# A change to a kernel

A Trainium2 kernel in raw Bass. Each change is traced through the code before it is run; then its result is given, and at the end why.

## The inputs

From the reference program:

~~~python
kernel_name = 'mk_vit_tower_d2_tok_img768_r4_dcd939'
~~~

The reference program's inputs, by name, type and shape:

~~~text
x: float32 [8, 3, 128, 128]
L0_tok_W: float32 [192, 768]
L0_tok_b: float32 [192]
L0_attn_w_inp: float32 [1, 192, 576]
L0_attn_b_inp: float32 [576]
L0_attn_w_out: float32 [1, 192, 192]
L0_attn_b_out: float32 [192]
L0_attn_omega: float32 [16, 16]
L0_ffn_Wg: float32 [192, 4]
L0_ffn_bg: float32 [4]
L0_ffn_Wge: float32 [4, 192, 8]
L0_ffn_bge: float32 [4, 8]
L0_ffn_W1: float32 [32, 192, 768]
L0_ffn_b1: float32 [32, 768]
L0_ffn_W2: float32 [32, 768, 192]
L0_ffn_b2: float32 [32, 192]
L1_attn_Wq: float32 [192, 192]
L1_attn_bq: float32 [192]
L1_attn_Wk: float32 [192, 192]
L1_attn_bk: float32 [192]
L1_attn_Wv: float32 [192, 192]
L1_attn_bv: float32 [192]
L1_attn_Wo: float32 [192, 192]
L1_attn_bo: float32 [192]
L1_ffn_gate_weight: float32 [8, 192]
L1_ffn_gate_bias: float32 [8]
L1_ffn_w1: float32 [8, 128, 192]
L1_ffn_w2: float32 [8, 192, 128]
L1_ffn_w3: float32 [8, 128, 192]
L1_ffn_sw1: float32 [128, 192]
L1_ffn_sw2: float32 [192, 128]
L1_ffn_sw3: float32 [128, 192]
~~~

## The kernel

This version passes the check below. Parts that the changes do not touch are left out, as marked.

~~~python
from contextlib import ExitStack, nullcontext
import numpy as np
import concourse.bass as bass
from concourse import mybir
F32 = mybir.dt.float32
I32 = mybir.dt.int32
U32 = mybir.dt.uint32
ALU = mybir.AluOpType
ACT = mybir.ActivationFunctionType
X = mybir.AxisListType.X
P = 128
NIMG, NCH, IMG, PATCH = 8, 3, 128, 16
SIDE = IMG // PATCH
SEQ = SIDE * SIDE
TOK = NIMG * SEQ
NT = TOK // P
IPT = P // SEQ
D = 192
DA, DB = P, D - P
PD = NCH * PATCH * PATCH
KP = PD // P
H, HD = 12, 16
HPAD = 32
HG = P // HPAD
HB = H // HG
NPAIR = H // 2
VW = HD + 1
LN_EPS = 1e-5
RFM_EPS = 1e-6
G, EG = 4, 8
NE = G * EG
HID = 768
KH = HID // P
PICKS = 4
NOV = (TOK * PICKS) // P - 1
SLOTS = (NE + NOV) * P
XW = D + DB
XR = XW + 1
RING = 4
ROUNDS = NE // RING
OV_ROUNDS = -(-NOV // RING)
OVPAD = (OV_ROUNDS + 1) * RING
E1, INTER = 8, 128
N1 = E1 + 1
BIG = 1.0e30
BANK = 512
CONST = {}
# ... lines 48 to 53 left out
NCONST = _at
def shape_constants():
    c = np.zeros((P, NCONST), np.float32)
    def put(name, a):
        c[:, CONST[name][0]:CONST[name][1]] = a
# ... lines 59 to 80 left out
def vit_tower(nc, dram, consts, out, dbg=None):
    es = ExitStack()
    with es:
        def sb(name, shape, dt=F32):
            return es.enter_context(nc.sbuf_tensor(name, shape, dt))
        def sem(name):
            return es.enter_context(nc.semaphore(name))
        x_slots = nc.dram_tensor("x_slots", ((NE + OVPAD) * P, XR), F32).ap()
        y_picks = nc.dram_tensor("y_picks", (PICKS * TOK + P, D), F32).ap()
        cst = sb("cst", [P, NCONST])
        def const(name, rows=P, cols=None):
            a, b = CONST[name]
            return cst[0:rows, a:(b if cols is None else a + cols)]
# ... lines 94 to 110 left out
        xnT = sb("xnT", [P, 2, TOK])
        wqkv0 = sb("wqkv0", [P, 2, 3 * D])
        bqk0 = sb("bqk0", [P, 3])
        bv = [sb(f"bv{a}", [P, D // 2]) for a in range(2)]
        wo = [sb(f"wo{a}", [P, 2, D]) for a in range(2)]
        bo = [sb(f"bo{a}", [P, D]) for a in range(2)]
        omega8 = sb("omega8", [HD, P // HD, HD])
        omega_bd = sb("omega_bd", [P, P])
        wqkv1 = sb("wqkv1", [P, 2, 3 * D])
# ... lines 120 to 135 left out
        attT = sb("attT", [P, NT, 2, P])
        wroute = sb("wroute", [P, 2, G + NE])
# ... lines 138 to 179 left out
        gate_rows, gate_wT, gate_b = empty_row[0:E1, 0:XW], sb("gate_wT", [P, 2, E1]), sb("gate_b", [P, E1])
        score, biased = sb("score", [P, NT, E1]), sb("biased", [P, NT, E1])
# ... lines 182 to 187 left out
        ps = es.enter_context(nc.psum_tensor("ps", [P, 8, BANK], F32))
        x_in_dma = [sem(f"x_in_dma{c}") for c in range(NCH)]
        wtok_dma, ident_dma, const_dma, attn0_dma, attn1_dma = sem("wtok_dma"), sem("ident_dma"), sem("const_dma"), sem("attn0_dma"), sem("attn1_dma")
        pads_zeroed = sem("pads_zeroed")
        x_by_col_ready = [sem(f"x_by_col_ready{c}") for c in range(NCH)]
        wtokT_mm, wtokT_sb = sem("wtokT_mm"), sem("wtokT_sb")
        patches_mm, patches_act, patches_dve = sem("patches_mm"), sem("patches_act"), sem("patches_dve")
# ... lines 195 to 197 left out
        xn_ready, xnT_mm, xnT_sb = sem("xn_ready"), sem("xnT_mm"), sem("xnT_sb")
        omega_mm, omega_sb = sem("omega_mm"), sem("omega_sb")
        qkT0_mm, qkT0_sb = sem("qkT0_mm"), sem("qkT0_sb")
        v_mm, v_sb = sem("v_mm"), sem("v_sb")
        qk_mm, feat_centred, feat_exp, qk_pad_ready = sem("qk_mm"), sem("feat_centred"), sem("feat_exp"), sem("qk_pad_ready")
        rope_sum = sem("rope_sum")
        qk_padT_mm, qk_padT_sb = sem("qk_padT_mm"), sem("qk_padT_sb")
# ... lines 205 to 207 left out
        route_dma, empty_dma, empty_ready = sem("route_dma"), sem("empty_dma"), sem("empty_ready")
# ... lines 209 to 222 left out
        gate_mm, score_ready = sem("gate_mm"), sem("score_ready")
# ... lines 224 to 226 left out
        ident = const("ident")
        def number_of_ov_tiles(engine):
            engine.wait_ge(tile_info_ready, TILE_INFO)
            return engine.value_load(ov_tiles[0:1, 0:1], min_val=0, max_val=NOV)
        def where_tile(engine, tiles, ov_round, step):
            if ov_round is None or (isinstance(ov_round, int) and ov_round * RING + step < 0):
                return nullcontext()
            return engine.If(tiles > ov_round * RING + step)
        def rounds(engine, tiles, body):
            body(0, None, True)
            with engine.Fori(1, ROUNDS - 1) as i:
                body(i, None, False)
            body(ROUNDS - 1, -1, False)
            with engine.Fori(0, OV_ROUNDS) as r:
                with engine.If(tiles > r * RING):
                    body(r + ROUNDS, r, False)
                engine.nop()
        NATTN = 8
        def load_columns(q, dst, src, done):
            q.dma_start(dst[:, 0, :], src[0:DA, :]).then_inc(done, 16)
            q.dma_start(dst[0:DB, 1, :], src[DA:D, :]).then_inc(done, 16)
        def load_bv(q, dst, src, done):
            s = src.rearrange("(j p d) -> p j d", p=2, d=HD)
            for par in range(2):
                q.dma_start(dst[par * SEQ:(par + 1) * SEQ, :].rearrange("p (j d) -> p j d", d=HD),
                            s[par:par + 1].to_broadcast([SEQ, NPAIR, HD])).then_inc(done, 16)
        def load_row(q, dst, src, done):
            q.dma_start(dst[:, :], src.unsqueeze(0).to_broadcast([P, src.shape[0]])).then_inc(done, 16)
        def patch_job(copy, n):
            c, part = n // 2, n % 2
            dst = patchesT[:, 2 * c:2 * c + 2, :].rearrange("p k (s w) -> p k s w", w=SIDE)[:, :, :, part * 4:part * 4 + 4]
            src = ps[:, PATCH_BANK[n], :].rearrange("p (w k s) -> p k s w", w=4, k=2)
            return copy(dst, src)
        def regroup_channel(copy, c):
            return copy(x_by_col[:, c].rearrange("p w (r q) -> p w r q", q=PATCH),
                        x_in[:, c, :].rearrange("p (r w q) -> p w r q", w=SIDE, q=PATCH))
        block = es.enter_context(nc.Block())
        @block.sync
        def _(sp):
            xv = dram["x"].rearrange("b c (hp hh r) w -> c hh b hp (r w)", hp=SIDE, hh=2)
            for c in range(NCH):
                for hh in range(2):
                    sp.dma_start(x_in[hh * SEQ:(hh + 1) * SEQ, c, :], xv[c, hh]).then_inc(x_in_dma[c], 16)
            sp.dma_start(cst[:, P:NCONST], consts[:, P:NCONST]).then_inc(const_dma, 16)
            load_row(sp, btok[:, :], dram["L0_tok_b"], attn0_dma)
            load_columns(sp, wqkv0, dram["L0_attn_w_inp"][0], attn0_dma)
            sp.dma_start(bqk0[:, :], dram["L0_attn_b_inp"][0:2 * D].rearrange("(c p) -> p c", p=P), allow_slow_non_contiguous=True).then_inc(attn0_dma, 16)
            load_bv(sp, bv[0], dram["L0_attn_b_inp"][2 * D:3 * D], attn0_dma)
            sp.dma_start(omega8[:, :, :], dram["L0_attn_omega"].unsqueeze(1).to_broadcast([HD, P // HD, HD])).then_inc(attn0_dma, 16)
            load_columns(sp, wo[0], dram["L0_attn_w_out"][0], attn0_dma)
            load_row(sp, bo[0], dram["L0_attn_b_out"], attn0_dma)
            w1v = wqkv1[:, :, :]
            for n, name in enumerate(("L1_attn_Wq", "L1_attn_Wk", "L1_attn_Wv")):
                load_columns(sp, w1v[:, :, n * D:(n + 1) * D], dram[name], attn1_dma)
            load_row(sp, bqk1[:, 0:D], dram["L1_attn_bq"], attn1_dma)
            load_row(sp, bqk1[:, D:2 * D], dram["L1_attn_bk"], attn1_dma)
            load_bv(sp, bv[1], dram["L1_attn_bv"], attn1_dma)
            load_columns(sp, wo[1], dram["L1_attn_Wo"], attn1_dma)
            load_row(sp, bo[1], dram["L1_attn_bo"], attn1_dma)
            pw = dram["L0_ffn_Wge"].rearrange("g d e -> d g e")
            for c, (a, b) in enumerate(((0, DA), (DA, D))):
                sp.dma_start(wroute[0:b - a, c, 0:G], dram["L0_ffn_Wg"][a:b, :]).then_inc(route_dma, 16)
                sp.dma_start(wroute[0:b - a, c, G:G + NE].rearrange("p (g e) -> p g e", g=G), pw[a:b]).then_inc(route_dma, 16)
            sp.dma_start(broute[:, 0:G], dram["L0_ffn_bg"].unsqueeze(0).to_broadcast([P, G])).then_inc(route_dma, 16)
            sp.dma_start(broute[:, G:G + NE], dram["L0_ffn_bge"].rearrange("g e -> (g e)").unsqueeze(0).to_broadcast([P, NE])).then_inc(route_dma, 16)
            sp.dma_start(b1_rows[:, :], dram["L0_ffn_b1"]).then_inc(route_dma, 16)
            sp.dma_start(b2_rows[:, :], dram["L0_ffn_b2"]).then_inc(route_dma, 16)
            sp.wait_ge(empty_ready, 2)
            sp.dma_start(x_slots[0:SLOTS, :].rearrange("(r p) c -> p r c", p=P), empty_row[:, :].unsqueeze(1).to_broadcast([P, SLOTS // P, XR])).then_inc(empty_dma, 16)
            def load_expert(e, u, done):
                one = bass.ds(e, 1)
                w1d = dram["L0_ffn_W1"][one, :, :].rearrange("a d m -> (a d) m")
                sp.dma_start(w1[:, u, :], w1d[0:DA, :]).then_inc(done, 16)
                sp.dma_start(w1_tail[0:DB, u, :], w1d[DA:D, 0:HID // 2]).then_inc(done, 16)
                sp.dma_start(w1_tail[DB:P, u, :], w1d[DA:D, HID // 2:HID]).then_inc(done, 16)
                sp.dma_start(w2[:, u], dram["L0_ffn_W2"][one, :, :].rearrange("a (c p) d -> p (a c) d", p=P)).then_inc(done, 16)
            def load_rows(tile, u, done):
                sp.dma_start(x_rows[:, u, :], x_slots[bass.ds(tile * P, P), :]).then_inc(done, 16)
            for u in range(RING):
                load_expert(u, u, w_dma[u])
            sp.wait_ge(embed_mm, NT)
            for m, (name, shared) in enumerate((("L1_ffn_w1", "L1_ffn_sw1"), ("L1_ffn_w3", "L1_ffn_sw3"))):
                tail = slice(m * DB, (m + 1) * DB)
                sp.dma_start(w13_raw[:, 0, m, :], dram[shared][:, 0:DA]).then_inc(ffn_dma, 16)
                sp.dma_start(w13_raw_tail[:, 0, tail], dram[shared][:, DA:D]).then_inc(ffn_dma, 16)
                w = dram[name].rearrange("e i d -> i e d")
                sp.dma_start(w13_raw[:, 1:N1, m, :], w[:, :, 0:DA]).then_inc(ffn_dma, 16)
                sp.dma_start(w13_raw_tail[:, 1:N1, tail], w[:, :, DA:D]).then_inc(ffn_dma, 16)
            sp.dma_start(w2_raw[:, 0, :], dram["L1_ffn_sw2"][0:DA, :]).then_inc(ffn_dma, 16)
            sp.dma_start(w2_raw_tail[:, 0, :], dram["L1_ffn_sw2"][DA:D, :]).then_inc(ffn_dma, 16)
            w = dram["L1_ffn_w2"].rearrange("e d i -> d e i")
            sp.dma_start(w2_raw[:, 1:N1, :], w[0:DA]).then_inc(ffn_dma, 16)
            sp.dma_start(w2_raw_tail[:, 1:N1, :], w[DA:D]).then_inc(ffn_dma, 16)
            sp.wait_ge(empty_dma, 16)
            sp.dma_start(gate_rows[:, 0:D], dram["L1_ffn_gate_weight"]).then_inc(ffn_dma, 16)
            sp.dma_start(gate_rows[:, D:XW], dram["L1_ffn_gate_weight"][:, DA:D]).then_inc(ffn_dma, 16)
            load_row(sp, gate_b, dram["L1_ffn_gate_bias"], ffn_dma)
            sp.wait_ge(scatter_dma, 16 * PICKS * NT)
# ... lines 325 to 410 left out
        def _(act):
# ... lines 412 to 414 left out
            def turned_tokens(r):
                act.wait_ge(moments, (r + 1) * NT)
                act.activation(rstd[:, :, 0], mv[:, :, 1], ACT.Sqrt, bias=const("ln_eps")).then_inc(deviation, 1)
                for t in range(NT):
                    act.wait_ge(xnT_mm, r * NT + t + 1)
                    act.copy(xnT[:, :, t * P:(t + 1) * P], ps[:, 2 * t + 1, 0:2 * P].rearrange("p (c n) -> p c n", c=2)).then_inc(xnT_sb, 1)
# ... lines 421 to 433 left out
            def attention(a):
                for t in range(NT):
                    act.wait_ge(qk_padT_mm, NT * a + t + 1)
                    bank = TURN_BANK[a][t]
                    act.copy(qk_padT[:, t].rearrange("p (b j) n -> p b (j n)", b=2), ps[:, bank:bank + 2, 0:HB * P]).then_inc(qk_padT_sb, 1)
                if a == 1:
                    for t in range(NT):
                        act.wait_ge(centred, t + 1)
                        act.activation(probs[:, t].rearrange("p h k -> p (h k)"), probs[:, t].rearrange("p h k -> p (h k)"),
                                       ACT.Exp, scale=float(HD) ** -0.5).then_inc(probs_exp, 1)
                for t in range(NT):
                    act.wait_ge(probsT_mm, NT * a + t + 1)
                    act.copy(probsT[:, t].rearrange("p (b j) n -> p b (j n)", b=2), ps[:, 2 * t:2 * t + 2, 0:NPAIR // 2 * P]).then_inc(probsT_sb, 1)
                for t in range(NT):
                    act.wait_ge(attT_mm, NT * a + t + 1)
                    act.copy(attT[:, t], ps[:, 2 * t + 1, 0:2 * P].rearrange("p (c n) -> p c n", c=2)).then_inc(attT_sb, 1)
            attention(0)
            turned_tokens(1)
# ... lines 452 to 467 left out
            act.wait_ge(ffn_wT_mm, N1 + 1)
            act.copy(gate_wT[:, :, :].rearrange("p c e -> p (c e)"), ps[:, 2, 0:2 * E1]).then_inc(ffn_w13T_sb, 1)
            tiles = number_of_ov_tiles(act)
            def gelus(i, ov_round, first):
                for u in range(RING):
                    tile = i * RING + u
                    with where_tile(act, tiles, ov_round, u):
                        act.wait_ge(up_mm, tile + 1)
                        for c in range(KH):
                            last = act.activation(hidden[:, u % 2, c, :], ps[:, 2 + 2 * (u % 2) + c // 3, (c % 3) * P:(c % 3 + 1) * P], ACT.Gelu,
                                                  bias=b1T[:, c, bass.ds(tile, 1)])
                        last.then_inc(gelu_done, 1)
            rounds(act, tiles, gelus)
            turned_tokens(2)
            attention(1)
            turned_tokens(3)
            act.wait_ge(gate_mm, 1)
            act.activation(score[:, :, :].rearrange("p t e -> p (t e)"), ps[:, 4, 0:NT * E1], ACT.Sigmoid).then_inc(score_ready, 1)
            def silus(n, u, first=False):
                act.wait_ge(up1_mm, n + 1)
                if not first:
                    act.wait_ge(gated_ready, n - 1)
                act.activation(silu[:, u, :], ps[:, 2 * u, :], ACT.Silu).then_inc(silu_done, 1)
# ... lines 491 to 497 left out
        def _(pe):
            pe.wait_ge(ident_dma, 16)
            pe.wait_ge(wtok_dma, 32)
            for k in range(KP):
                o = (k % 2) * D
                nc.tensor.transpose(ps[:, k // 2, o:o + DA], wtok[:, 0, k * P:(k + 1) * P], ident)
                nc.tensor.transpose(ps[:, k // 2, o + DA:o + D], wtok[0:DB, 1, k * P:(k + 1) * P], ident[0:DB, 0:DB]).then_inc(wtokT_mm, 1)
            for n in range(2 * NCH):
                c, part = n // 2, n % 2
# ... lines 507 to 523 left out
            def turn_tokens(r):
                for t in range(NT):
                    pe.wait_ge(xn_ready, r * NT + t + 1)
                    for c in range(2):
                        last = nc.tensor.transpose(ps[:, 2 * t + 1, c * P:(c + 1) * P], xn[:, t, c * P:(c + 1) * P], ident)
                    last.then_inc(xnT_mm, 1)
            def values(wv):
                w = wv.rearrange("p c (j q d) -> p c q j d", q=2, d=HD)
                for b in range(NIMG):
                    for q in range(2):
                        dst = ps[q * SEQ:(q + 1) * SEQ, 6 + b // 4, (b % 4) * (D // 2):(b % 4 + 1) * (D // 2)]
                        for c, rows in ((0, DA), (1, DB)):
                            last = nc.tensor.matmul(dst, xnT[0:rows, c, b * SEQ:(b + 1) * SEQ], w[0:rows, c, q],
                                                    start=(c == 0), stop=(c == 1))
                    if b % 4 == 3:
                        last.then_inc(v_mm, 1)
            def attention(a):
                for t in range(NT):
                    pe.wait_ge(qk_pad_ready, NT * a + t + 1)
                    if a == 0 and t == 1:
                        pe.wait_ge(v_sb, 4)
                    if TURN_BANK[a][t] in TURN_BANK[a][:t]:
                        pe.wait_ge(qk_padT_sb, NT * a + TURN_BANK[a].index(TURN_BANK[a][t]) + 1)
                    if a == 1 and t == 2:
                        pe.wait_ge(qk_biased, NT)
                    for j in range(2 * HB):
                        last = nc.tensor.transpose(ps[:, TURN_BANK[a][t] + j // HB, (j % HB) * P:(j % HB + 1) * P],
                                                   qk_pad[:, t].rearrange("p h f -> p (h f)")[:, j * P:(j + 1) * P], ident)
                    last.then_inc(qk_padT_mm, 1)
                for t in range(NT):
                    if t == 0:
                        pe.wait_ge(qk_padT_sb, NT * a + (3 if a else 1))
                    if t == 1:
                        pe.wait_ge(qk_padT_sb, NT * a + NT)
                        pe.wait_ge(v_sb, 4 * (a + 1))
                    if t >= 2:
                        pe.wait_ge(scores_read, NT * a + t - 1)
                    for i in range(HG):
                        for j in range(HB):
                            for b in range(IPT):
                                rows, cols = slice(i * HPAD, i * HPAD + HD), slice(b * SEQ, (b + 1) * SEQ)
                                last = nc.tensor.matmul(ps[b * SEQ:(b + 1) * SEQ, 4 * (t % 2) + i, j * SEQ:(j + 1) * SEQ],
                                                        qk_padT[rows, t, j, cols], qk_padT[rows, t, HB + j, cols], start=True, stop=True)
                    last.then_inc(scores_mm, 1)
                for t in range(NT):
                    pe.wait_ge(scores_read, NT * a + (3 if t < 2 else 4))
                    if a == 1:
                        pe.wait_ge(probs_exp, t + 1)
                    for j in range(NPAIR):
                        last = nc.tensor.transpose(ps[:, 2 * t + j // 3, (j % 3) * P:(j % 3 + 1) * P],
                                                   probs[:, t, 2 * j:2 * j + 2, :].rearrange("p h k -> p (h k)"), ident)
                    last.then_inc(probsT_mm, 1)
                pe.wait_ge(v_sb, 4 * (a + 1))
                for t in range(NT):
                    pe.wait_ge(probsT_sb, NT * a + t + 1)
                    for b in range(IPT):
                        for j in range(NPAIR):
                            last = nc.tensor.matmul(ps[b * SEQ:(b + 1) * SEQ, 2 * t, j * 2 * VW:(j + 1) * 2 * VW],
                                                    probsT[:, t, j, b * SEQ:(b + 1) * SEQ], v_bd[:, IPT * t + b, j, :], start=True, stop=True)
                    last.then_inc(att_mm, 1)
                for t in range(NT):
                    pe.wait_ge(att_ready, NT * a + t + 1)
                    for c in range(2):
                        last = nc.tensor.transpose(ps[:, 2 * t + 1, c * P:(c + 1) * P], att[:, t, c * P:(c + 1) * P], ident)
                    last.then_inc(attT_mm, 1)
                for t in range(NT):
                    pe.wait_ge(attT_sb, NT * a + t + 1)
                    for c, rows in ((0, DA), (1, DB)):
                        last = nc.tensor.matmul(ps[:, 2 * t, 0:D], attT[0:rows, t, c, :], wo[a][0:rows, c, :], start=(c == 0), stop=(c == 1))
                    last.then_inc(proj_mm, 1)
            turn_tokens(0)
            pe.wait_ge(attn0_dma, 16 * ATTN0_LOADS)
            pe.wait_ge(xnT_sb, NT)
            for c in range(3):
                for k, rows in ((0, DA), (1, DB)):
                    last = nc.tensor.matmul(ps[:, c, :], wqkv0[0:rows, k, c * P:(c + 1) * P], xnT[0:rows, k, :], start=(k == 0), stop=(k == 1))
                last.then_inc(qkT0_mm, 1)
            values(wqkv0[:, :, 2 * D:3 * D])
            nc.tensor.transpose(ps[:, 3, 0:HD], omega8[:, :, :].rearrange("f h d -> f (h d)"), ident[0:HD, 0:HD]).then_inc(omega_mm, 1)
            pe.wait_ge(omega_sb, 1)
            pe.wait_ge(qkT0_sb, 3)
            for t in range(NT):
                for c in range(3):
                    last = nc.tensor.matmul(ps[:, t, c * P:(c + 1) * P], qkT0[:, c, t * P:(t + 1) * P], omega_bd[:, :], start=True, stop=True)
                last.then_inc(qk_mm, 1)
            attention(0)
            turn_tokens(1)
            pe.wait_ge(route_dma, 16 * ROUTE_LOADS)
            for t in range(NT):
                pe.wait_ge(xnT_sb, NT + t + 1)
                for k, rows in ((0, DA), (1, DB)):
                    last = nc.tensor.matmul(ps[:, 0, t * (G + NE):(t + 1) * (G + NE)], xnT[0:rows, k, t * P:(t + 1) * P], wroute[0:rows, k, :],
                                            start=(k == 0), stop=(k == 1))
            last.then_inc(logits_mm, 1)
            for c in range(KH):
                nc.tensor.transpose(ps[:, 5, c * NE:(c + 1) * NE], b1_rows[:, c * P:(c + 1) * P], ident[0:NE, 0:NE])
            pe.wait_ge(chosen_ready, 1)
            seen = ps[:, 2, 0:(NT + 1) * NE].rearrange("p (t e) -> p t e", e=NE)
            nc.tensor.matmul(seen[:, 0:NT], const("before"), chosen[:, :, :], start=True, stop=False)
# ... lines 623 to 630 left out
            pe.wait_ge(extra_col_ready, 1)
            nc.tensor.matmul(ps[0:NE, 4, 0:1], const("before", NE, NE), extra_col[:, :], start=True, stop=True).then_inc(extra_at_mm, 1)
            pe.wait_ge(ov_onehot_ready, 1)
            for c in range(KH):
                nc.tensor.matmul(ps[:, 5, 256 + c * NOV:256 + (c + 1) * NOV], b1_rows[:, c * P:(c + 1) * P], ov_onehot[:, :], start=True, stop=True)
            nc.tensor.matmul(ps[0:1, 5, 384:384 + NOV], const("row", NE), ov_onehot[:, :], start=True, stop=True).then_inc(ov_mm, 1)
            pe.wait_ge(comb_ready, 1)
            for t in range(NT):
# ... lines 639 to 664 left out
            def rows_in(i, u):
                pe.wait_ge(x_dma[u], 16 * (i + 1))
                for c in range(2):
                    last = nc.tensor.transpose(ps[:, u % 2, c * P:(c + 1) * P], x_rows[:, u, c * P:(c + 1) * P], ident)
                last.then_inc(rowsT_mm, 1)
# ... lines 670 to 699 left out
            pe.wait_ge(y_ready, tiles + NE)
            turn_tokens(2)
            pe.wait_ge(attn1_dma, 16 * ATTN1_LOADS)
            for t in range(NT):
                pe.wait_ge(xnT_sb, 2 * NT + (NT if t == 3 else t + 1))
                for k, rows in ((0, DA), (1, DB)):
                    last = nc.tensor.matmul(ps[:, t, 0:2 * D], xnT[0:rows, k, t * P:(t + 1) * P], wqkv1[0:rows, k, 0:2 * D], start=(k == 0), stop=(k == 1))
                last.then_inc(qk_mm, 1)
            values(wqkv1[:, :, 2 * D:3 * D])
            attention(1)
            turn_tokens(3)
            for t in range(NT):
                pe.wait_ge(xnT_sb, 3 * NT + t + 1)
                for k, rows in ((0, DA), (1, DB)):
                    last = nc.tensor.matmul(ps[:, 4, t * E1:(t + 1) * E1], xnT[0:rows, k, t * P:(t + 1) * P], gate_wT[0:rows, k, :], start=(k == 0), stop=(k == 1))
            last.then_inc(gate_mm, 1)
            def up1(n, u, first=False):
                if not first:
                    pe.wait_ge(gated_ready, n - 1)
                w, wt = w13T[:, n], w13T_tail[:, n]
                for m in range(2):
                    nc.tensor.matmul(ps[:, 2 * u + m, :], w[:, m, :], xnT[:, 0, :], start=True, stop=False)
                for m in range(2):
                    rows = slice(m * DB, (m + 1) * DB)
                    last = nc.tensor.matmul(ps[:, 2 * u + m, :], wt[rows, :], xnT[rows, 1, :], start=False, stop=True)
                last.then_inc(up1_mm, 1)
            def down1(n, u, first=False):
                pe.wait_ge(gated_ready, n + 1)
                if not first:
                    pe.wait_ge(summed, n - 1)
                w = w2T[:, n]
                for t in range(NT):
                    last = nc.tensor.matmul(ps[:, 6 - 2 * u + t // 2, (t % 2) * D:(t % 2 + 1) * D], gated[:, u, t * P:(t + 1) * P], w, start=True, stop=True)
                last.then_inc(down1_mm, 1)
            up1(0, 0, True)
            up1(1, 1, True)
            down1(0, 0, True)
            pe.wait_ge(score_ready, 1)
            up1(2, 0)
            down1(1, 1, True)
            for i in range(1, N1 // 2):
# ... lines 741 to 746 left out
        def _(dve):
            steps = [0]
            def step(ins):
                steps[0] += 1
                ins.then_inc(dve_step, 1)
                return steps[0]
            def after(n):
                dve.wait_ge(dve_step, n)
            def layer_norm(r):
                dve.wait_ge(deviation, r + 1)
                after(step(dve.reciprocal(rstd[:, :, 0], rstd[:, :, 0])))
                for t in range(NT):
                    dve.tensor_scalar(xn[:, t, 0:D], h[:, t], mv[:, t, 0:1], rstd[:, t], ALU.subtract, ALU.mult)
                    dve.tensor_scalar(xn[:, t, D:XW], h[:, t, DA:D], mv[:, t, 0:1], rstd[:, t], ALU.subtract, ALU.mult).then_inc(xn_ready, 1)
            def token_moments(r, t):
                dve.wait_ge(h_ready, r * NT + t + 1)
                after(step(dve.bn_stats(stats[:, t], h[:, t])))
                dve.bn_aggr(mv[:, t], stats[:, t]).then_inc(moments, 1)
            def values_out(a):
                for g in range(2):
                    dve.wait_ge(v_mm, 2 * a + g + 1)
                    for q in range(2):
                        rows = slice(q * SEQ, (q + 1) * SEQ)
                        dve.tensor_tensor(v_bd[rows, 4 * g:4 * g + 4, :, q * VW:q * VW + HD],
                                          ps[rows, 6 + g, 0:2 * D].rearrange("p (b j d) -> p b j d", b=4, d=HD),
                                          bv[a][rows, :].rearrange("p (j d) -> p j d", d=HD).unsqueeze(1).to_broadcast([SEQ, 4, NPAIR, HD]),
                                          ALU.add).then_inc(v_sb, 1)
            def attention(a):
                for t in range(NT):
                    dve.wait_ge(scores_mm, NT * a + t + 1)
                    src = ps[:, 4 * (t % 2):4 * (t % 2) + 4, 0:HB * SEQ].rearrange("p i (j k) -> p i j k", j=HB)
                    dst = probs[:, t].rearrange("p (j i) k -> p i j k", i=HG)
                    mask = const("future" if a else "causal").unsqueeze(1).unsqueeze(1).to_broadcast([P, HG, HB, SEQ])
                    dve.tensor_tensor(dst, src, mask, ALU.add if a else ALU.mult).then_inc(scores_read, 1)
                    if a == 1:
                        dve.wait_ge(scores_read, NT * a + t + 1)
                        after(step(dve.tensor_reduce(rowmax[:, t], probs[:, t], X, ALU.max)))
                        dve.tensor_tensor(probs[:, t], probs[:, t], rowmax[:, t].unsqueeze(2).to_broadcast([P, H, SEQ]), ALU.subtract).then_inc(centred, 1)
                for t in range(NT):
                    dve.wait_ge(att_mm, NT * a + t + 1)
                    o = ps[:, 2 * t, 0:H * VW].rearrange("p (h c) -> p h c", c=VW)
                    if a == 0:
                        after(step(dve.tensor_scalar(rden[:, t], o[:, :, HD], RFM_EPS * HD, None, ALU.add)))
                        after(step(dve.reciprocal(rden[:, t], rden[:, t])))
                    else:
                        after(step(dve.reciprocal(rden[:, t], o[:, :, HD])))
                    dve.tensor_tensor(att[:, t, 0:D].rearrange("p (h c) -> p h c", c=HD), o[:, :, 0:HD],
                                      rden[:, t].unsqueeze(2).to_broadcast([P, H, HD]), ALU.mult).then_inc(att_ready, 1)
                for t in range(NT):
                    dve.wait_ge(proj_mm, NT * a + t + 1)
                    dve.wait_ge(hb_ready, NT * a + t + 1)
                    dve.tensor_tensor(h[:, t], ps[:, 2 * t, 0:D], hb[:, t], ALU.add).then_inc(h_ready, 1)
                    token_moments(2 * a + 1, t)
            dve.wait_ge(x_in_dma[0], 32)
            regroup_channel(dve.tensor_copy, 0).then_inc(x_by_col_ready[0], 1)
            for c in range(KP // 2):
                dve.wait_ge(wtokT_mm, 2 * c + 2)
# ... lines 804 to 806 left out
            for n in range(1, 2 * NCH, 2):
                dve.wait_ge(patches_mm, n + 1)
                patch_job(dve.tensor_copy, n).then_inc(patches_dve, 1)
            dve.wait_ge(attn0_dma, 16 * ATTN0_LOADS)
            for t in range(NT):
                dve.wait_ge(embed_mm, t + 1)
                dve.tensor_tensor(h[:, t], ps[:, t % 3, 0:D], btok[:, :], ALU.add).then_inc(h_ready, 1)
                token_moments(0, t)
            layer_norm(0)
            dve.wait_ge(pads_zeroed, 5)
            values_out(0)
            dve.wait_ge(omega_mm, 1)
            dve.tensor_tensor(omega_bd[:, :].rearrange("p (h f) -> p h f", f=HD),
                              ps[:, 3, 0:HD].unsqueeze(1).to_broadcast([P, P // HD, HD]),
                              const("headblock").unsqueeze(2).to_broadcast([P, P // HD, HD]), ALU.mult).then_inc(omega_sb, 1)
            for t in range(NT):
                dve.wait_ge(qk_mm, t + 1)
                s = ps[:, t, 0:2 * D].rearrange("p (h f) -> p h f", f=HD)
                step(dve.tensor_reduce(fsum[:, t], s, X, ALU.add))
# ... lines 826 to 828 left out
                after(step(dve.tensor_scalar(foff[:, t, H:2 * H], fsum[:, t, H:2 * H], 0.5, fmax[:, t], ALU.mult, ALU.add)))
                dve.tensor_tensor(turned[:, t].rearrange("p (h f) -> p h f", f=HD), s,
                                  foff[:, t].unsqueeze(2).to_broadcast([P, 2 * H, HD]), ALU.subtract).then_inc(feat_centred, 1)
            attention(0)
            layer_norm(1)
            dve.wait_ge(route_dma, 16 * ROUTE_LOADS)
            dve.wait_ge(logits_mm, 1)
            lg = ps[:, 0, 0:NT * (G + NE)].rearrange("p (t c) -> p t c", t=NT)
            step(dve.tensor_tensor(ggl[:, :, :], lg[:, :, 0:G], broute[:, 0:G].unsqueeze(1).to_broadcast([P, NT, G]), ALU.add))
            after(step(dve.tensor_tensor(gel[:, :, :].rearrange("p (t g) e -> p t (g e)", t=NT), lg[:, :, G:G + NE],
                                         broute[:, G:G + NE].unsqueeze(1).to_broadcast([P, NT, NE]), ALU.add)))
            def top2(jobs):
                def each(ins):
                    after([step(ins(*job)) for job in jobs][-1])
                for r in range(2):
# ... lines 844 to 852 left out
                    if r == 0:
                        each(lambda v, hot, work, rest, best, at, n: dve.scalar_tensor_tensor(
                            out=rest, in0=hot[0], scalar=-BIG, in1=v, op0=ALU.mult, op1=ALU.add))
            def group_job(values):
                return (values, [pick_g[:, r] for r in range(2)], work_g[:, :, :], rest_g[:, :, :],
                        [best[:, r, 0:NT] for r in range(2)], first_of[:, 0:NT], G)
# ... lines 859 to 864 left out
            def by_expert(x):
                return x.rearrange("p t g -> p (t g)").unsqueeze(2).to_broadcast([P, NT * G, EG])
# ... lines 867 to 872 left out
            count, place = ps[:, 2, NT * NE:(NT + 1) * NE], ps[:, 2, 0:NT * NE].rearrange("p (t e) -> p t e", t=NT)
            def extra_tiles(dst, src):
                after(step(dve.tensor_scalar(dst, src, float(P), None, ALU.is_gt)))
                for m in range(2, NT):
                    ins = dve.scalar_tensor_tensor(out=dst, in0=src, scalar=float(m * P), in1=dst, op0=ALU.is_gt, op1=ALU.add)
                    if m < NT - 1:
                        after(step(ins))
                return ins
# ... lines 881 to 887 left out
            def take(dst, values):
                after(step(dve.tensor_tensor(picked[:, :, :].rearrange("p (k t) e -> p k (t e)", k=PICKS),
                                             pick[:, :, :, :].rearrange("p k t e -> p k (t e)"),
                                             values.rearrange("p t e -> p (t e)").unsqueeze(1).to_broadcast([P, PICKS, NT * NE]), ALU.mult)))
                return dve.tensor_reduce(dst, picked[:, :, :], X, ALU.add)
# ... lines 893 to 926 left out
            def rows_out(i, u):
                dve.wait_ge(rowsT_mm, i * RING + u + 1)
                dve.tensor_copy(x_rowsT[:, u % 2], ps[:, u % 2, 0:2 * P].rearrange("p (c n) -> p c n", c=2)).then_inc(rowsT_sb, 1)
            def results(i, ov_round, first):
                for u in range(RING):
                    with where_tile(dve, tiles, ov_round, u):
                        with where_tile(dve, tiles, ov_round, u + 2):
                            rows_out(i + (u + 2) // RING, (u + 2) % RING)
                        dve.wait_ge(down_mm, i * RING + u + 1)
                        if not first:
                            dve.wait_ge(y_dma[u], 16 * i)
                        dve.tensor_copy(y_rows[:, u, :], ps[:, 6 + u % 2, 0:D]).then_inc(y_ready, 1)
# ... lines 939 to 958 left out
            def rotate(t):
                x2 = turned[:, t].rearrange("p (m n r) -> p m n r", m=2, r=2)
                s2 = rope_swap[:, t, 0:2 * D].rearrange("p (m n r) -> p m n r", m=2, r=2)
                sin = const("rope_sin").rearrange("p (n r) -> p n r", r=2)
                dve.wait_ge(qk_biased, t + 1)
                for r in range(2):
                    n = step(dve.tensor_tensor(s2[:, :, :, r], x2[:, :, :, 1 - r], sin[:, :, r].unsqueeze(1).to_broadcast([P, 2, D // 2]), ALU.mult))
                after(n)
                dve.wait_ge(rope_cos_part, t + 1)
                dve.tensor_tensor(qk_pad[:, t, :, 0:HD], fexp[:, t], rope_swap[:, t, 0:2 * D].rearrange("p (h f) -> p h f", f=HD), ALU.add).then_inc(qk_pad_ready, 1)
# ... lines 969 to 992 left out
            after(step(dve.tensor_tensor(cw[:, :, :], cw[:, :, :], score_sum[:, :].unsqueeze(2).to_broadcast([P, NT, E1]), ALU.mult)))
            def gate_product(n, u, first=False):
                dve.wait_ge(silu_done, n + 1)
                if not first:
                    dve.wait_ge(down1_mm, n - 1)
                dve.tensor_tensor(gated[:, u, :], silu[:, u, :], ps[:, 2 * u + 1, :], ALU.mult).then_inc(gated_ready, 1)
            def add_expert(n, u):
                dve.wait_ge(down1_mm, n + 1)
                dve.wait_ge(summed, n)
                for t in range(NT):
                    ins = dve.scalar_tensor_tensor(out=h[:, t], in0=ps[:, 6 - 2 * u + t // 2, (t % 2) * D:(t % 2 + 1) * D],
                                                   scalar=cw[:, t, bass.ds(n - 1, 1)], in1=h[:, t], op0=ALU.mult, op1=ALU.add)
                ins.then_inc(summed, 1)
# ... lines 1006 to 1020 left out
            add_expert(N1 - 1, 0)
TILE_INFO = 2
W_LOADS = 4
ROUTE_LOADS = 4 + 4
TURN_BANK = ((4, 6, 4, 6), (4, 0, 2, 4))
PATCH_BANK = [3, 4, 5, 6, 7, 3]
ATTN0_LOADS = 1 + 2 + 1 + 2 + 1 + 2 + 1
ATTN1_LOADS = 6 + 2 + 2 + 2 + 1
LAST_H = 4
FFN_LOADS = 8 + 4 + 3
_INS = ['x', 'L0_tok_W', 'L0_tok_b', 'L0_attn_w_inp', 'L0_attn_b_inp', 'L0_attn_w_out', 'L0_attn_b_out', 'L0_attn_omega',
# ... lines 1032 to 1034 left out
def kernel(**inputs):
# ... lines 1036 to 1038 left out
    arrays, dram = {}, {}
    for name in _INS:
        a = np.ascontiguousarray(inputs[name])
        arrays[f"in_{name}"] = a
        dram[name] = nc.dram_tensor(f"in_{name}", a.shape, F32, kind="ExternalInput").ap()
    arrays["shape_constants"] = shape_constants()
    consts = nc.dram_tensor("shape_constants", (P, NCONST), F32, kind="ExternalInput").ap()
    out = nc.dram_tensor("out", (NIMG, SEQ, D), F32, kind="ExternalOutput").ap()
# ... lines 1047 to 1049 left out
~~~

## The check

Each version is built for the chip and then run in the instruction-level simulator with its race detector on. The run must end, and the outputs must be finite and agree with the reference within bounds. A version can fail by a data race, a semaphore race, a deadlock, NaN or inf, wrong values, a read of memory that it has not written, or a refusal by the build. The simulator fills memory that was never written with NaN and refuses most reads of bytes that still belong to an earlier tile.

## Change 1, to the kernel above

~~~diff
--- before.py
+++ after.py
@@ -188,7 +188,7 @@
         ps = es.enter_context(nc.psum_tensor("ps", [P, 8, BANK], F32))
         x_in_dma = [sem(f"x_in_dma{c}") for c in range(NCH)]
         wtok_dma, ident_dma, const_dma, attn0_dma, attn1_dma = sem("wtok_dma"), sem("ident_dma"), sem("const_dma"), sem("attn0_dma"), sem("attn1_dma")
-        pads_zeroed = sem("pads_zeroed")
+        pads_zeroed, wo_zeroed = sem("pads_zeroed"), sem("wo_zeroed")
         x_by_col_ready = [sem(f"x_by_col_ready{c}") for c in range(NCH)]
         wtokT_mm, wtokT_sb = sem("wtokT_mm"), sem("wtokT_sb")
         patches_mm, patches_act, patches_dve = sem("patches_mm"), sem("patches_act"), sem("patches_dve")
@@ -245,6 +245,9 @@
         def load_columns(q, dst, src, done):
             q.dma_start(dst[:, 0, :], src[0:DA, :]).then_inc(done, 16)
             q.dma_start(dst[0:DB, 1, :], src[DA:D, :]).then_inc(done, 16)
+        def load_columns_twice(q, dst, src, done):
+            load_columns(q, dst, src, done)
+            q.dma_start(dst[DB:P, 1, :], src[DA:D, :]).then_inc(done, 16)
         def load_bv(q, dst, src, done):
             s = src.rearrange("(j p d) -> p j d", p=2, d=HD)
             for par in range(2):
@@ -269,7 +272,7 @@
                     sp.dma_start(x_in[hh * SEQ:(hh + 1) * SEQ, c, :], xv[c, hh]).then_inc(x_in_dma[c], 16)
             sp.dma_start(cst[:, P:NCONST], consts[:, P:NCONST]).then_inc(const_dma, 16)
             load_row(sp, btok[:, :], dram["L0_tok_b"], attn0_dma)
-            load_columns(sp, wqkv0, dram["L0_attn_w_inp"][0], attn0_dma)
+            load_columns_twice(sp, wqkv0, dram["L0_attn_w_inp"][0], attn0_dma)
             sp.dma_start(bqk0[:, :], dram["L0_attn_b_inp"][0:2 * D].rearrange("(c p) -> p c", p=P), allow_slow_non_contiguous=True).then_inc(attn0_dma, 16)
             load_bv(sp, bv[0], dram["L0_attn_b_inp"][2 * D:3 * D], attn0_dma)
             sp.dma_start(omega8[:, :, :], dram["L0_attn_omega"].unsqueeze(1).to_broadcast([HD, P // HD, HD])).then_inc(attn0_dma, 16)
@@ -277,16 +280,16 @@
             load_row(sp, bo[0], dram["L0_attn_b_out"], attn0_dma)
             w1v = wqkv1[:, :, :]
             for n, name in enumerate(("L1_attn_Wq", "L1_attn_Wk", "L1_attn_Wv")):
-                load_columns(sp, w1v[:, :, n * D:(n + 1) * D], dram[name], attn1_dma)
+                load_columns_twice(sp, w1v[:, :, n * D:(n + 1) * D], dram[name], attn1_dma)
             load_row(sp, bqk1[:, 0:D], dram["L1_attn_bq"], attn1_dma)
             load_row(sp, bqk1[:, D:2 * D], dram["L1_attn_bk"], attn1_dma)
             load_bv(sp, bv[1], dram["L1_attn_bv"], attn1_dma)
             load_columns(sp, wo[1], dram["L1_attn_Wo"], attn1_dma)
             load_row(sp, bo[1], dram["L1_attn_bo"], attn1_dma)
             pw = dram["L0_ffn_Wge"].rearrange("g d e -> d g e")
-            for c, (a, b) in enumerate(((0, DA), (DA, D))):
-                sp.dma_start(wroute[0:b - a, c, 0:G], dram["L0_ffn_Wg"][a:b, :]).then_inc(route_dma, 16)
-                sp.dma_start(wroute[0:b - a, c, G:G + NE].rearrange("p (g e) -> p g e", g=G), pw[a:b]).then_inc(route_dma, 16)
+            for rows, c, (a, b) in ((slice(0, DA), 0, (0, DA)), (slice(0, DB), 1, (DA, D)), (slice(DB, P), 1, (DA, D))):
+                sp.dma_start(wroute[rows, c, 0:G], dram["L0_ffn_Wg"][a:b, :]).then_inc(route_dma, 16)
+                sp.dma_start(wroute[rows, c, G:G + NE].rearrange("p (g e) -> p g e", g=G), pw[a:b]).then_inc(route_dma, 16)
             sp.dma_start(broute[:, 0:G], dram["L0_ffn_bg"].unsqueeze(0).to_broadcast([P, G])).then_inc(route_dma, 16)
             sp.dma_start(broute[:, G:G + NE], dram["L0_ffn_bge"].rearrange("g e -> (g e)").unsqueeze(0).to_broadcast([P, NE])).then_inc(route_dma, 16)
             sp.dma_start(b1_rows[:, :], dram["L0_ffn_b1"]).then_inc(route_dma, 16)
@@ -482,7 +485,8 @@
             attention(1)
             turned_tokens(3)
             act.wait_ge(gate_mm, 1)
-            act.activation(score[:, :, :].rearrange("p t e -> p (t e)"), ps[:, 4, 0:NT * E1], ACT.Sigmoid).then_inc(score_ready, 1)
+            act.activation(score[:, :, :].rearrange("p (t b) e -> p b t e", b=2), ps[:, 4:8:2, 0:NT // 2 * E1].rearrange("p b (t e) -> p b t e", e=E1),
+                           ACT.Sigmoid).then_inc(score_ready, 1)
             def silus(n, u, first=False):
                 act.wait_ge(up1_mm, n + 1)
                 if not first:
@@ -529,19 +533,20 @@
                     last.then_inc(xnT_mm, 1)
             def values(wv):
                 w = wv.rearrange("p c (j q d) -> p c q j d", q=2, d=HD)
+                def dst(b, q):
+                    return ps[q * SEQ:(q + 1) * SEQ, 6 + b // 4, (b % 4) * (D // 2):(b % 4 + 1) * (D // 2)]
                 for b in range(NIMG):
                     for q in range(2):
-                        dst = ps[q * SEQ:(q + 1) * SEQ, 6 + b // 4, (b % 4) * (D // 2):(b % 4 + 1) * (D // 2)]
-                        for c, rows in ((0, DA), (1, DB)):
-                            last = nc.tensor.matmul(dst, xnT[0:rows, c, b * SEQ:(b + 1) * SEQ], w[0:rows, c, q],
-                                                    start=(c == 0), stop=(c == 1))
-                    if b % 4 == 3:
-                        last.then_inc(v_mm, 1)
+                        nc.tensor.matmul(dst(b, q), xnT[:, 0, b * SEQ:(b + 1) * SEQ], w[:, 0, q], start=(b % 4 == 0), stop=False, skip_group_check=True)
+                for k in range(NIMG // 2):
+                    for b in (k, k + 4):
+                        rows = slice(b // 4 * DB, (b // 4 + 1) * DB)
+                        for q in range(2):
+                            last = nc.tensor.matmul(dst(b, q), xnT[rows, 1, b * SEQ:(b + 1) * SEQ], w[rows, 1, q], start=False, stop=True, skip_group_check=True)
+                last.then_inc(v_mm, 2)
             def attention(a):
                 for t in range(NT):
                     pe.wait_ge(qk_pad_ready, NT * a + t + 1)
-                    if a == 0 and t == 1:
-                        pe.wait_ge(v_sb, 4)
                     if TURN_BANK[a][t] in TURN_BANK[a][:t]:
                         pe.wait_ge(qk_padT_sb, NT * a + TURN_BANK[a].index(TURN_BANK[a][t]) + 1)
                     if a == 1 and t == 2:
@@ -552,7 +557,7 @@
                     last.then_inc(qk_padT_mm, 1)
                 for t in range(NT):
                     if t == 0:
-                        pe.wait_ge(qk_padT_sb, NT * a + (3 if a else 1))
+                        pe.wait_ge(qk_padT_sb, NT * a + (3 if a else NT))
                     if t == 1:
                         pe.wait_ge(qk_padT_sb, NT * a + NT)
                         pe.wait_ge(v_sb, 4 * (a + 1))
@@ -586,34 +591,37 @@
                     for c in range(2):
                         last = nc.tensor.transpose(ps[:, 2 * t + 1, c * P:(c + 1) * P], att[:, t, c * P:(c + 1) * P], ident)
                     last.then_inc(attT_mm, 1)
+                pe.wait_ge(wo_zeroed, 2)
                 for t in range(NT):
                     pe.wait_ge(attT_sb, NT * a + t + 1)
-                    for c, rows in ((0, DA), (1, DB)):
-                        last = nc.tensor.matmul(ps[:, 2 * t, 0:D], attT[0:rows, t, c, :], wo[a][0:rows, c, :], start=(c == 0), stop=(c == 1))
+                    for c in range(2):
+                        last = nc.tensor.matmul(ps[:, 2 * t, 0:D], attT[:, t, c, :], wo[a][:, c, :], start=(c == 0), stop=(c == 1))
                     last.then_inc(proj_mm, 1)
             turn_tokens(0)
             pe.wait_ge(attn0_dma, 16 * ATTN0_LOADS)
             pe.wait_ge(xnT_sb, NT)
+            nc.tensor.transpose(ps[:, 3, 0:HD], omega8[:, :, :].rearrange("f h d -> f (h d)"), ident[0:HD, 0:HD]).then_inc(omega_mm, 1)
             for c in range(3):
-                for k, rows in ((0, DA), (1, DB)):
-                    last = nc.tensor.matmul(ps[:, c, :], wqkv0[0:rows, k, c * P:(c + 1) * P], xnT[0:rows, k, :], start=(k == 0), stop=(k == 1))
-                last.then_inc(qkT0_mm, 1)
-            values(wqkv0[:, :, 2 * D:3 * D])
-            nc.tensor.transpose(ps[:, 3, 0:HD], omega8[:, :, :].rearrange("f h d -> f (h d)"), ident[0:HD, 0:HD]).then_inc(omega_mm, 1)
+                nc.tensor.matmul(ps[:, c, :], wqkv0[:, 0, c * P:(c + 1) * P], xnT[:, 0, :], start=True, stop=False)
+            for c in range(3):
+                rows = slice(c % 2 * DB, (c % 2 + 1) * DB)
+                nc.tensor.matmul(ps[:, c, :], wqkv0[rows, 1, c * P:(c + 1) * P], xnT[rows, 1, :], start=False, stop=True).then_inc(qkT0_mm, 1)
             pe.wait_ge(omega_sb, 1)
             pe.wait_ge(qkT0_sb, 3)
             for t in range(NT):
                 for c in range(3):
                     last = nc.tensor.matmul(ps[:, t, c * P:(c + 1) * P], qkT0[:, c, t * P:(t + 1) * P], omega_bd[:, :], start=True, stop=True)
                 last.then_inc(qk_mm, 1)
+            values(wqkv0[:, :, 2 * D:3 * D])
             attention(0)
             turn_tokens(1)
             pe.wait_ge(route_dma, 16 * ROUTE_LOADS)
             for t in range(NT):
                 pe.wait_ge(xnT_sb, NT + t + 1)
-                for k, rows in ((0, DA), (1, DB)):
-                    last = nc.tensor.matmul(ps[:, 0, t * (G + NE):(t + 1) * (G + NE)], xnT[0:rows, k, t * P:(t + 1) * P], wroute[0:rows, k, :],
-                                            start=(k == 0), stop=(k == 1))
+                nc.tensor.matmul(ps[:, t, 0:G + NE], xnT[:, 0, t * P:(t + 1) * P], wroute[:, 0, :], start=True, stop=False)
+            for t in range(NT):
+                rows = slice(t % 2 * DB, (t % 2 + 1) * DB)
+                last = nc.tensor.matmul(ps[:, t, 0:G + NE], xnT[rows, 1, t * P:(t + 1) * P], wroute[rows, 1, :], start=False, stop=True)
             last.then_inc(logits_mm, 1)
             for c in range(KH):
                 nc.tensor.transpose(ps[:, 5, c * NE:(c + 1) * NE], b1_rows[:, c * P:(c + 1) * P], ident[0:NE, 0:NE])
@@ -700,18 +708,24 @@
             pe.wait_ge(y_ready, tiles + NE)
             turn_tokens(2)
             pe.wait_ge(attn1_dma, 16 * ATTN1_LOADS)
-            for t in range(NT):
-                pe.wait_ge(xnT_sb, 2 * NT + (NT if t == 3 else t + 1))
-                for k, rows in ((0, DA), (1, DB)):
-                    last = nc.tensor.matmul(ps[:, t, 0:2 * D], xnT[0:rows, k, t * P:(t + 1) * P], wqkv1[0:rows, k, 0:2 * D], start=(k == 0), stop=(k == 1))
-                last.then_inc(qk_mm, 1)
+            for pair in range(0, NT, 2):
+                for t in (pair, pair + 1):
+                    pe.wait_ge(xnT_sb, 2 * NT + (NT if t == 3 else t + 1))
+                    nc.tensor.matmul(ps[:, t, 0:2 * D], xnT[:, 0, t * P:(t + 1) * P], wqkv1[:, 0, 0:2 * D], start=True, stop=False)
+                for t in (pair, pair + 1):
+                    rows = slice(t % 2 * DB, (t % 2 + 1) * DB)
+                    nc.tensor.matmul(ps[:, t, 0:2 * D], xnT[rows, 1, t * P:(t + 1) * P], wqkv1[rows, 1, 0:2 * D], start=False, stop=True).then_inc(qk_mm, 1)
             values(wqkv1[:, :, 2 * D:3 * D])
             attention(1)
             turn_tokens(3)
+            def gate_out(t):
+                return ps[:, 4 + 2 * (t % 2), t // 2 * E1:(t // 2 + 1) * E1]
             for t in range(NT):
                 pe.wait_ge(xnT_sb, 3 * NT + t + 1)
-                for k, rows in ((0, DA), (1, DB)):
-                    last = nc.tensor.matmul(ps[:, 4, t * E1:(t + 1) * E1], xnT[0:rows, k, t * P:(t + 1) * P], gate_wT[0:rows, k, :], start=(k == 0), stop=(k == 1))
+                nc.tensor.matmul(gate_out(t), xnT[:, 0, t * P:(t + 1) * P], gate_wT[:, 0, :], start=(t < 2), stop=False, skip_group_check=True)
+            for t in range(NT):
+                rows = slice(t % 2 * DB, (t % 2 + 1) * DB)
+                last = nc.tensor.matmul(gate_out(t), xnT[rows, 1, t * P:(t + 1) * P], gate_wT[rows, 1, :], start=False, stop=True, skip_group_check=True)
             last.then_inc(gate_mm, 1)
             def up1(n, u, first=False):
                 if not first:
@@ -733,8 +747,8 @@
                 last.then_inc(down1_mm, 1)
             up1(0, 0, True)
             up1(1, 1, True)
+            pe.wait_ge(score_ready, 1)
             down1(0, 0, True)
-            pe.wait_ge(score_ready, 1)
             up1(2, 0)
             down1(1, 1, True)
             for i in range(1, N1 // 2):
@@ -797,6 +811,8 @@
                     dve.wait_ge(hb_ready, NT * a + t + 1)
                     dve.tensor_tensor(h[:, t], ps[:, 2 * t, 0:D], hb[:, t], ALU.add).then_inc(h_ready, 1)
                     token_moments(2 * a + 1, t)
+            for a in range(2):
+                dve.memset(wo[a][DB:P, 1, :], 0.0).then_inc(wo_zeroed, 1)
             dve.wait_ge(x_in_dma[0], 32)
             regroup_channel(dve.tensor_copy, 0).then_inc(x_by_col_ready[0], 1)
             for c in range(KP // 2):
@@ -813,8 +829,6 @@
                 dve.tensor_tensor(h[:, t], ps[:, t % 3, 0:D], btok[:, :], ALU.add).then_inc(h_ready, 1)
                 token_moments(0, t)
             layer_norm(0)
-            dve.wait_ge(pads_zeroed, 5)
-            values_out(0)
             dve.wait_ge(omega_mm, 1)
             dve.tensor_tensor(omega_bd[:, :].rearrange("p (h f) -> p h f", f=HD),
                               ps[:, 3, 0:HD].unsqueeze(1).to_broadcast([P, P // HD, HD]),
@@ -829,11 +843,13 @@
                 after(step(dve.tensor_scalar(foff[:, t, H:2 * H], fsum[:, t, H:2 * H], 0.5, fmax[:, t], ALU.mult, ALU.add)))
                 dve.tensor_tensor(turned[:, t].rearrange("p (h f) -> p h f", f=HD), s,
                                   foff[:, t].unsqueeze(2).to_broadcast([P, 2 * H, HD]), ALU.subtract).then_inc(feat_centred, 1)
+            dve.wait_ge(pads_zeroed, 5)
+            values_out(0)
             attention(0)
             layer_norm(1)
             dve.wait_ge(route_dma, 16 * ROUTE_LOADS)
             dve.wait_ge(logits_mm, 1)
-            lg = ps[:, 0, 0:NT * (G + NE)].rearrange("p (t c) -> p t c", t=NT)
+            lg = ps[:, 0:NT, 0:G + NE]
             step(dve.tensor_tensor(ggl[:, :, :], lg[:, :, 0:G], broute[:, 0:G].unsqueeze(1).to_broadcast([P, NT, G]), ALU.add))
             after(step(dve.tensor_tensor(gel[:, :, :].rearrange("p (t g) e -> p t (g e)", t=NT), lg[:, :, G:G + NE],
                                          broute[:, G:G + NE].unsqueeze(1).to_broadcast([P, NT, NE]), ALU.add)))
@@ -1021,11 +1037,11 @@
             add_expert(N1 - 1, 0)
 TILE_INFO = 2
 W_LOADS = 4
-ROUTE_LOADS = 4 + 4
-TURN_BANK = ((4, 6, 4, 6), (4, 0, 2, 4))
+ROUTE_LOADS = 6 + 4
+TURN_BANK = ((4, 0, 4, 0), (4, 0, 2, 4))
 PATCH_BANK = [3, 4, 5, 6, 7, 3]
-ATTN0_LOADS = 1 + 2 + 1 + 2 + 1 + 2 + 1
-ATTN1_LOADS = 6 + 2 + 2 + 2 + 1
+ATTN0_LOADS = 1 + 3 + 1 + 2 + 1 + 2 + 1
+ATTN1_LOADS = 9 + 2 + 2 + 2 + 1
 LAST_H = 4
 FFN_LOADS = 8 + 4 + 3
 _INS = ['x', 'L0_tok_W', 'L0_tok_b', 'L0_attn_w_inp', 'L0_attn_b_inp', 'L0_attn_w_out', 'L0_attn_b_out', 'L0_attn_omega',
~~~

### Trace

1. Hunks in order.
- New semaphore `wo_zeroed`.
- `load_columns_twice` fills `dst[DB:P, 1, :]`; used for `wqkv0`, `wqkv1`; `wroute` gets a third row set.
- Sigmoid reads `ps[:, 4:8:2, 0:16]`.
- `values`: all heads first, then tails, one `v_mm += 2`.
- PE `attention`: `v_sb` wait at `a==0, t==1` removed; score wait at `t==0` becomes `NT`; projection uses all 128 rows after `wo_zeroed >= 2`.
- Omega transpose moves up; qkT0 split into heads and tails; `values(wqkv0)` moves after the `qk_mm` loop.
- Router logits go to banks 0..3; layer-1 qk in pairs; gate logits to banks 4 and 6.
- `score_ready` wait moves before `down1(0, 0)`.
- DVE: memsets of `wo[a][64:128, 1, :]`; `values_out(0)` moves down; `lg` reshaped.
- `ROUTE_LOADS`, `TURN_BANK[0] = (4,0,4,0)`, `ATTN0_LOADS`, `ATTN1_LOADS`.

2. DMA counts. attn0: 1+3+1+2+1+2+1 = 11, as the constant. attn1: 9+1+1+2+2+1 = 16, as 9+2+2+2+1. route: 6+2+2 = 10. All agree. Are rows 64..127 of `xnT[:, 1]` written? `layer_norm` writes `xn[:, t, D:XW]` from `h[:, t, DA:D]`, so columns 128..255 hold the tail twice, and the transpose carries both copies. `gate_rows[:, D:XW]` gives `gate_wT` the same duplicate.

3. Omega and qkT0. `pe.wait_ge(xnT_sb, NT)` frees banks 1, 3, 5, 7 before the transpose into bank 3. Tails: c=0 rows 0..63 bank 0, c=1 rows 64..127 bank 1, c=2 rows 0..63 bank 2; different row tiles go to different banks. The `qk_mm` loop overwrites banks 0..3 after `omega_sb >= 1` and `qkT0_sb >= 3`. DVE now reaches the omega product straight after `layer_norm(0)`, so no cycle forms.

4. `values`, written-bits. The Trainium skill, "PSUM — Partial Sum Buffer", states that a starting matmul clears the bits of the whole bank on the quadrants it writes, and that a non-starting one overwrites where the bit is clear. b=0: q=0 clears bank 6 partitions 0..63, q=1 clears 64..127. b=1..3 write columns 96..383 with clear bits and overwrite. b=4 repeats this in bank 7. Tails add onto set bits. Rows 0..63 go only to bank 6 and rows 64..127 only to bank 7. `v_mm` jumps 0→2→4; waits 1, 2, 3, 4 are each met by one increment. Banks 6, 7 were last read under `xnT_sb`, already awaited.

5. `TURN_BANK[0] = (4,0,4,0)`. t=0 writes banks 4, 5, t=1 banks 0, 1, t=2 waits `qk_padT_sb >= 1`, t=3 waits `qk_padT_sb >= 2` (index of 0 is 1, plus 1). Banks 6, 7 are no longer touched, so dropping the `v_sb` wait is consistent; scores at t=1 (banks 4..7) keep `v_sb >= 4`. Scores at t=0 write banks 0..3 after `qk_padT_sb >= 4`, and `qk_pad_ready >= 4` was awaited for tile 3, whose features came from bank 3. Does t=1 overwrite banks 0, 1 while DVE reads `ps[:, 0]` or `ps[:, 1]`? It waits `qk_pad_ready >= 2`; the layer-0 producer of that count lies in left-out lines, though `feat_centred` of tile 1 follows both DVE reads.

6. Projection. `wo[a][64:128, 1]` is zeroed by DVE, disjoint from the DMA rows 0..63, ordered by `wo_zeroed >= 2`. `attT[64:128, t, 1]` comes from `att[:, t, 192:256]`, which the transpose already read; its writer is left out. If finite, times zero it adds nothing.

7. Router logits. Before: only bank 0. Now `nc.tensor.matmul(ps[:, t, 0:G + NE], ...)` after `pe.wait_ge(xnT_sb, NT + t + 1)`. ACT in `turned_tokens(1)` copies `ps[:, 2 * t + 1, 0:2 * P]`: copy 0 reads bank 1 (`xnT_sb` 5), copy 1 bank 3 (6), copy 2 bank 5 (7), copy 3 bank 7 (8). PE: t=0 waits 5, writes bank 0; t=1 waits 6, writes bank 1, whose reader gave 5; t=2 waits 7, writes bank 2; t=3 waits 8, writes bank 3, whose reader gave 6. Banks 0 and 2 were read by DVE in the projection add, before `layer_norm(1)` raised `xn_ready`, which PE awaited. The writes are ordered.

8. Reading the logits. DVE: `lg = ps[:, 0:NT, 0:G + NE]` after `logits_mm >= 1`, shape [128, 4, 36] as before. Later PE writes: bank 5 transposes, outside banks 0..3; `seen` in bank 2 after `chosen_ready >= 1`, which derives from `ggl` and `gel`, both closed by `after(step(...))`. The `seen` matmul has `start=True`, so stale bits in bank 2 are cleared. Lines 623..630 and 639..664 are left out; they follow `chosen_ready` in PE order.

9. Layer-1 qk. Pair 0: t=0 waits 9, bank 0; t=1 waits 10, bank 1 (reader gave 9). Pair 2: t=2 waits 11, bank 2; t=3 waits 12, bank 3 (reader gave 10). Tails add in their own banks, `qk_mm` still rises by one per tile in order. `values(wqkv1)` then writes banks 6, 7 after `xnT_sb >= 12`.

10. Gate. `gate_out`: t=0 bank 4 columns 0..7, t=1 bank 6 0..7, t=2 bank 4 8..15, t=3 bank 6 8..15. Starts on t=0, 1 clear each bank; t=2, 3 overwrite; tails add, rows 0..63 to bank 4, rows 64..127 to bank 6. Bank 6 was read by DVE in the projection add of t=3, before `layer_norm(3)` and `xn_ready`. ACT meanwhile reads only odd banks. The sigmoid output `p (t b) e -> p b t e` sends (b, t') to tile 2t'+b, and the input (bank 4+2b, columns 8t') holds the same tile. Both are three free dimensions; dim 0 stays the partition.

11. After the gate. `up1(0,0)` and `up1(1,1)` write banks 0..3, away from 4 and 6. `down1(0, 0)` writes banks 6, 7, now behind `pe.wait_ge(score_ready, 1)`; `down1(1, 1)` on banks 4, 5 follows it. `score_ready` needs only `gate_mm`, so no cycle.

12. Cycle check on DVE. `values_out(0)` needs `v_mm`, raised by PE after the `qk_mm` loop with no wait in between; DVE has raised every `feat_centred` by then. DVE reads banks 0..3 while PE writes 6, 7. PE's `qk_pad_ready` waits depend on `feat_centred`, not on `v_sb`.

13. Weighing. Counts agree, no moved access lacks an order, and the shared-bank groups follow the written-bit rule. The riskiest new access is the sigmoid read of bank 6 against `down1(0, 0, True)`, closed by `pe.wait_ge(score_ready, 1)`; next is the transpose into banks 0, 1, resting on `qk_pad_ready >= 2`. Residual doubt lies with the check's treatment of `skip_group_check` and the pad columns of `att`. The forecast is a pass.

Verdict before the run: it passes the check (chance of passing: 80 in 100).

### Result

The version passed the check. It also gave the right result on a Trainium2 chip.

## Why change 1 passed

A near version failed with a data race:

~~~text
PsumBankConflict: PSUM bank conflict (core 0): Activation READ(ps) and the earlier PE WRITE(ps) both use PSUM bank 5, partitions 0-31, and nothing orders them: the earlier instruction is PE instruction #1368 and engine Activation is only synchronized with PE instructions through #1364.
Prior Instruction I-3254 :  PE Matmult wait:S[xnT_sb]>=14 out=[dt.float32@ps_set+2560:[[4096, 128], [1, 8]]] in=[dt.float32@gate_wT_set:[[16, 128], [1, 8]], dt.float32@xnT_set+128:[[1024, 128], [1, 128]]] start_tensor_calc=True stop_tensor_calc=False tile_size=(128, 128) tile_position=(0, 0) 
[cut]
~~~

From that version to this one:

~~~diff
--- before.py
+++ after.py
@@ -486,5 +486,5 @@
             turned_tokens(3)
             act.wait_ge(gate_mm, 1)
-            act.activation(score[:, :, :].rearrange("p (t b) e -> p b t e", b=2), ps[:, 4:6, 0:NT // 2 * E1].rearrange("p b (t e) -> p b t e", e=E1),
+            act.activation(score[:, :, :].rearrange("p (t b) e -> p b t e", b=2), ps[:, 4:8:2, 0:NT // 2 * E1].rearrange("p b (t e) -> p b t e", e=E1),
                            ACT.Sigmoid).then_inc(score_ready, 1)
             def silus(n, u, first=False):
@@ -720,5 +720,5 @@
             turn_tokens(3)
             def gate_out(t):
-                return ps[:, 4 + t % 2, t // 2 * E1:(t // 2 + 1) * E1]
+                return ps[:, 4 + 2 * (t % 2), t // 2 * E1:(t // 2 + 1) * E1]
             for t in range(NT):
                 pe.wait_ge(xnT_sb, 3 * NT + t + 1)
@@ -748,6 +748,6 @@
             up1(0, 0, True)
             up1(1, 1, True)
+            pe.wait_ge(score_ready, 1)
             down1(0, 0, True)
-            pe.wait_ge(score_ready, 1)
             up1(2, 0)
             down1(1, 1, True)
~~~

The tightest place is the gate. The change spreads the gate logits over two banks while ScalarE is still draining the transposes: `turned_tokens(3)` copies `ps[:, 2 * t + 1, 0:2 * P]`, banks 1, 3, 5, 7, raising `xnT_sb` to 13, 14, 15, 16. The head matmul of tile t waits only `pe.wait_ge(xnT_sb, 3 * NT + t + 1)`.

In the near version `gate_out` was `ps[:, 4 + t % 2, ...]`, so tile 1 wrote bank 5 after `xnT_sb >= 14`, while the copy out of bank 5 is the one that gives 15. The message names this matmul: I-3254, `wait:S[xnT_sb]>=14`, offset 2560 = 5 × 512. The Activation read is that copy: between raising `xnT_sb` to 14 and `act.wait_ge(gate_mm, 1)` ScalarE reads only banks 5 and 7, and the sigmoid comes after that wait, which follows every gate matmul. The Trainium skill, "PSUM — Partial Sum Buffer", states that two engines on one bank and quadrant collide whatever the columns.

`4 + 2 * (t % 2)` selects banks 4 and 6, which these copies never read. Bank 6 is also the output of `down1(0, 0, True)`, banks 6 and 7, and `pe.wait_ge(score_ready, 1)` now precedes it, which orders the sigmoid's read directly. No run shows that this move is needed: `down1(0, 0, True)` also waits `gated_ready >= 1`, which follows `silu_done`, raised by a ScalarE instruction issued after the sigmoid. The original kernel used bank 4 alone, first reused by `down1(1, 1, True)`, behind that wait.

The trace in hindsight. Step 10 decided it: gate logits in banks 4 and 6, away from ScalarE's odd-bank copies. Step 11 read the wait before `down1(0, 0, True)` correctly, but the near run does not test it. Step 4 is false in one point: the copies that raise `xnT_sb` read only odd banks, so they cover bank 7 and not bank 6. The last printed reader of bank 6 before the layer-0 `values` is DVE's `patch_job` for n = 3 (`PATCH_BANK[3] = 6`), which precedes `layer_norm(0)` and `xn_ready`, so the order still holds. Step 13 ranked the sigmoid read highest; the near run failed on the bank choice that step 10 closed in one sentence. Step 5 rested on the left-out producer of `qk_pad_ready`, step 6 on the left-out writer of `att[:, t, 192:256]`, step 8 on left-out PE lines. The pass settles these three and the doubt over `skip_group_check`: the build and the simulator accepted it, no race was reported, and the values agreed, on the chip too.

To carry over. When a matmul output moves to another PSUM bank, list which banks other engines may still be reading at the semaphore value the matmul waits for, tile by tile, and then find the next writer of the new bank and the wait that puts it behind the reader.
